# A change to a kernel

A Trainium2 kernel in raw Bass. Each change is traced through the code before it is run; then its result is given, and at the end why.

## The inputs

From the reference program:

~~~python
kernel_name = 'mk_metaformer_d4_conv_nchw256_r4_7f0809'
~~~

The reference program's inputs, by name, type and shape:

~~~text
x: float32 [8, 64, 32, 32]
L0_conv_w_qkv: float32 [768, 64]
L0_conv_w_out: float32 [64, 256]
L0_conv_b_out: float32 [64]
L0_ffn_Wg: float32 [64, 8]
L0_ffn_bg: float32 [8]
L0_ffn_W1: float32 [8, 64, 256]
L0_ffn_b1: float32 [8, 256]
L0_ffn_W2: float32 [8, 256, 64]
L0_ffn_b2: float32 [8, 64]
L1_conv_W: float32 [64, 64]
L1_conv_b: float32 [64]
L1_ffn_gate_w: float32 [64, 8]
L1_ffn_gate_b: float32 [8]
L1_ffn_W1: float32 [8, 64, 128]
L1_ffn_b1: float32 [8, 128]
L1_ffn_W2: float32 [8, 128, 64]
L1_ffn_b2: float32 [8, 64]
L2_conv_ln_w: float32 [64]
L2_conv_ln_b: float32 [64]
L2_conv_skip_scale: float32 [1]
L2_conv_proj_w: float32 [64, 64]
L2_conv_proj_b: float32 [64]
L2_conv_W_in: float32 [8, 66]
L2_conv_conv_w: float32 [48, 1, 3]
L2_conv_conv_b: float32 [48]
L2_conv_dt_bias: float32 [2]
L2_conv_A_log: float32 [2]
L2_conv_D: float32 [2]
L2_conv_rms_w: float32 [16]
L2_conv_W_out: float32 [16, 8]
L2_ffn_Wg: float32 [64, 8]
L2_ffn_bg: float32 [8]
L2_ffn_W1: float32 [8, 64, 256]
L2_ffn_b1: float32 [8, 256]
L2_ffn_W2: float32 [8, 256, 64]
L2_ffn_b2: float32 [8, 64]
L3_conv_w_reduce: float32 [64, 64]
L3_conv_w_span: float32 [9, 64]
L3_conv_gamma: float32 [64]
L3_conv_beta: float32 [64]
L3_ffn_Wr: float32 [64, 8]
L3_ffn_br: float32 [8]
L3_ffn_ln_g: float32 [8, 64]
L3_ffn_ln_b: float32 [8, 64]
L3_ffn_W1: float32 [8, 64, 256]
L3_ffn_b1: float32 [8, 256]
L3_ffn_W2: float32 [8, 256, 64]
L3_ffn_b2: float32 [8, 64]
~~~

## The kernel

This version passes the check below. Parts that the changes do not touch are left out, as marked.

~~~python
from contextlib import ExitStack
import numpy as np
import concourse.bass as bass
from concourse import mybir
FP32 = mybir.dt.float32
I32 = mybir.dt.int32
BF16 = mybir.dt.bfloat16
ALU = mybir.AluOpType
ACT = mybir.ActivationFunctionType
AX = mybir.AxisListType
B, C, S = 8, 64, 1024
R = 2
P = R * C
Q = B // R
T = 512
NT = Q * S // T
E = 8
# ... lines 18 to 21 left out
SPLIT, DM, DIN, DST, NH, HD = 8, 8, 16, 16, 2, 8
CHUNK = 32
NCH = S // CHUNK
SQ4 = P // CHUNK
UNITS4 = 2 * NH
PARTS = 3
# ... lines 28 to 31 left out
TAPS = 3
# ... lines 33 to 37 left out
LN_EPS = 1e-5
ARENA_N = 23600
CREDIT = 4
HIDDEN = {"L0": 2, "L1": 1, "L2": 2, "L3": 2}
def columns():
    sizes = [("ident", P), ("center", P), ("mean64", P), ("ones64", P), ("m_avg", C),
             ("pairs", P), ("heads", P), ("rank", E), ("eps5", 1), ("eps6", 1), ("eps10", 1), ("eps11", 1),
             ("l0_wkT", 256), ("l0_wvT", 256), ("l0_wq", 128), ("l0_woT", 128), ("l0_bo", 1),
             ("l1_wT", C), ("l1_b", C)]
    for name, blocks in HIDDEN.items():
# ... lines 48 to 54 stand in the diff
    at, out = 0, {}
    for name, n in sizes:
        out[name] = (at, n)
# ... lines 58 to 60 left out
class Count:
    def __init__(self, sem):
        self.sem, self.base = sem, 0
    def at(self, n):
        return n + self.base
class Chain:
    def __init__(self, eng, count, start=0):
        self.eng, self.count, self.start, self.n = eng, count, start, 0
# ... lines 69 to 72 left out
def build(nc, x_dram, w_dram, seg_dram, out_dram):
    ctx = ExitStack()
    with ctx:
# ... lines 76 to 78 left out
        def count(name):
            counts.append(Count(ctx.enter_context(nc.semaphore(name))))
            return counts[-1]
# ... lines 82 to 84 left out
        ARENA = sb("ARENA", [P, ARENA_N])
# ... lines 86 to 88 left out
        acc_dram = nc.dram_tensor("scratch_acc", (PARTS, P, S), BF16, kind="Internal").ap()
        eac_dram = nc.dram_tensor("scratch_eac", (P, S), FP32, kind="Internal").ap()
        end_dram = nc.dram_tensor("scratch_end", (P, NCH), FP32, kind="Internal").ap()
        gate_dram = nc.dram_tensor("scratch_g", (len(HIDDEN), NT, R, E, T), FP32, kind="Internal").ap()
        PS = ctx.enter_context(nc.psum_tensor("PS", [P, 8, T], FP32))
        def w(name, lo=0, hi=None, rows=slice(None)):
            at, n = COLS[name]
            return W[rows, at + lo:at + (n if hi is None else hi)]
# ... lines 97 to 105 left out
            def take(self, *shape):
                n = int(np.prod(shape))
                ap = self.room[:, self.used:self.used + n]
                self.used += n
                assert self.used <= self.room.shape[1], self.used
                if len(shape) == 2:
                    ap = ap.rearrange("p (a b) -> p a b", b=shape[1])
                if len(shape) == 3:
                    ap = ap.rearrange("p (a b c) -> p a b c", b=shape[1], c=shape[2])
                return ap
        ROUTED = slice(ARENA_N - Q * S, ARENA_N)
        loaded = count("loaded")
        loaded_rest = count("loaded_rest")
        FIRST = COLS["L0_wg"][0]
# ... lines 120 to 125 stand in the diff
        ln_inverted = count("ln_inverted")
        ln_normed = count("ln_normed")
# ... lines 128 to 178 left out
        c_exp = count("c_exp")
# ... lines 180 to 185 left out
        c_in_x = [count(f"c_in_x{k}") for k in range(2)]
        c_kept = count("c_kept")
        c_kept_b = count("c_kept_b")
        c_kept_c = count("c_kept_c")
# ... lines 190 to 196 stand in the diff
        o_gain = count("o_gain")
        c_mixed = count("c_mixed")
# ... lines 199 to 203 left out
        c_summed = count("c_summed")
        c_xd = count("c_xd")
        c_xs = count("c_xs")
# ... lines 207 to 214 left out
        m_acc = count("m_acc")
        m_bent = count("m_bent")
        m_kept = count("m_kept")
# ... lines 218 to 247 left out
        with nc.Block() as block:
            @block.sync
            def _(sp):
                xv = x_dram.rearrange("(q r) c s -> (r c) q s", r=R)
                for r in range(R):
                    src = x_dram.rearrange("(q r) c s -> r c q s", r=R)[r]
                    sp.dma_start(X[half(r), :].rearrange("c (q s) -> c q s", q=Q), src).then_inc(loaded.sem, 16)
                sp.dma_start(W[:, 0:FIRST], w_dram[:, 0:FIRST]).then_inc(loaded.sem, 16)
                sp.dma_start(W[:, FIRST:], w_dram[:, FIRST:]).then_inc(loaded_rest.sem, 16)
                sp.wait_ge(loaded.sem, CREDIT + 48)
            @block.gpsimd
            def _(pool):
                for c in counts:
                    pool.sem_inc(c.sem, CREDIT)
        for c in counts:
            c.base = CREDIT
        loaded.base += 48
        def tile(buf, t):
# ... lines 266 to 320 stand in the diff
            SQ, LOG, INV, LOG2, INV2 = (a.take(FLY, T) for _ in range(5))
            assert a.used <= ROUTED.start
            with nc.Block() as block:
                @block.tensor
                def _(pe):
                    with pe.Fori(0, NT // FLY) as i:
                        for k in range(FLY):
                            pe.wait_ge(ln_twice.sem, ln_twice.at(i * FLY + (k + 1 - FLY)))
                            nc.tensor.matmul(PS[:, k, :], w("center"), tile(src, i * FLY + k),
                                             start=True, stop=True).then_inc(ln_centered.sem, 1)
                        for k in range(FLY):
                            pe.wait_ge(ln_squared.sem, ln_squared.at(i * FLY + (k + 1)))
                            nc.tensor.matmul(PS[:, FLY + k, :], w("mean64"), SQ[:, k, :],
                                             start=True, stop=True).then_inc(ln_varied.sem, 1)
                @block.scalar
                def _(act):
                    act.preload_act_table_set(LN_EXP)
                    with act.Fori(0, NT // FLY) as i:
                        for k in range(FLY):
                            act.wait_ge(ln_centered.sem, ln_centered.at(i * FLY + (k + 1)))
                            nc.scalar.activation(SQ[:, k, :], PS[:, k, :], ACT.Square)\
                                .then_inc(ln_squared.sem, 1)
                        for k in range(FLY):
# ... lines 344 to 346 left out
                            nc.scalar.activation(LOG2[:, k, :], PS[:, FLY + k, :], ACT.Ln, bias=w("eps10"),
                                                 scale=1.0 + LN_EPS).then_inc(ln_log.sem, 1)
# ... lines 349 to 354 left out
                def _(dve):
                    with dve.Fori(0, NT // FLY) as i:
                        for k in range(FLY):
                            t = i * FLY + k
                            dve.wait_ge(ln_inverted.sem, ln_inverted.at(t * 2 + 2))
                            nc.vector.tensor_tensor(tile(once, t), PS[:, k, :], INV[:, k, :], ALU.mult)\
                                .then_inc(ln_normed.sem, 1)
                            nc.vector.tensor_tensor(tile(twice, t), PS[:, k, :], INV2[:, k, :], ALU.mult)\
                                .then_inc(ln_twice.sem, 1)
# ... lines 364 to 367 left out
        def experts(layer, over_all=False, norms=1, router=None):
            blocks = HIDDEN[layer]
            NB = E * blocks
            NORMS = norms
            renorm = norms == 2
            G = T // TOK
            GR = G * R
            a = Arena()
            XS, H = a.take(2, T), a.take(4, R * T)
# ... lines 377 to 379 left out
            WB, TMP, SUM = a.take(2, E, T), a.take(2, T), a.take(2, T)
            RT = a.take(2, T)
            gates = gate_dram[sorted(HIDDEN).index(layer)]
            SQ, CEN, VAR, INV, NEWT = (a.take(T) if norms else None for _ in range(5))
            L, M, SC, S1, S2, GATE = (a.take(GR, E) for _ in range(6))
            EX, EY = a.take(GR, E + 1), a.take(GR, E + 1)
# ... lines 386 to 444 left out
                def _(pool):
                    def tile_of(t, k):
                        for e in range(1, E):
                            pool.wait_ge(e_scaled.sem, e_scaled.at(t * E + (e + 1)))
                            if e > 1:
                                pool.wait_ge(e_added.sem, e_added.at(t * (E - 1) + (e - 1)))
                            nc.gpsimd.tensor_tensor(SUM[:, k, :], SUM[:, k, :], TMP[:, e % 2, :], ALU.add)\
                                .then_inc(e_added.sem, 1)
                    with pool.Fori(0, NT // 2) as i:
                        for k in range(2):
                            tile_of(i * 2 + k, k)
# ... lines 456 to 458 left out
                    def center(p, k, n):
                        if n:
                            pe.wait_ge(g_taken.sem, g_taken.at(p + 1))
                        else:
                            pe.wait_ge(g_rows.sem, g_rows.at(p))
                        mm(PS[:, SIDE, :], w("center"), XS[:, k, :] if n else tile(X, p),
                           start=True, stop=True).then_inc(ln_centered.sem, 1)
                    def vary(p, k, n):
                        pe.wait_ge(ln_squared.sem, ln_squared.at(p * NORMS + (n + 1)))
                        mm(PS[:, SIDE, :], w("mean64"), SQ, start=True, stop=True).then_inc(ln_varied.sem, 1)
# ... lines 469 to 545 left out
                    def square(p, n):
                        act.wait_ge(ln_taken.sem, ln_taken.at(p * (2 * NORMS) + (2 * n + 1)))
                        f(SQ, CEN, ACT.Square).then_inc(ln_squared.sem, 1)
# ... lines 549 to 722 left out
        def linear_attention():
            a = Arena()
            XIN, PC, PT, XT = a.take(2, S), a.take(2, S), a.take(R, JS, 2 * P), a.take(JS, R, C)
            NM, SUM, GT, CT = a.take(2 * R), a.take(2 * R), a.take(2 * P), a.take(2 * R, P)
# ... lines 727 to 732 left out
                def _(sp):
                    for k in range(2):
                        sp.dma_start(XIN[:, k, :], XN[:, k * S:(k + 1) * S]).then_inc(a_input[k].sem, 16)
                    with sp.Fori(0, Q // 2 - 1) as i:
                        for k in range(2):
                            sp.wait_ge(a_out.sem, a_out.at((i * 2 + k + 1) * 2))
                            sp.dma_start(XIN[:, k, :], XN[:, bass.ds(i * (2 * S) + (k + 2) * S, S)])\
                                .then_inc(a_input[k].sem, 16)
                    sp.wait_ge(loaded_rest.sem, loaded_rest.at(16))
# ... lines 742 to 882 left out
        def similarity():
            a = Arena()
            XS, XH = a.take(2, S), a.take(2, S)
            SQ, RN = a.take(S), a.take(S)
            TT = [a.take(R, JS, C) for _ in range(2)]
            RL, R2 = a.take(R, S), a.take(R, S)
            NB = JS * R
# ... lines 890 to 905 left out
                def _(sp):
                    for k in range(2):
                        sp.dma_start(XS[:, k, :], XN[:, k * S:(k + 1) * S]).then_inc(s_input[k].sem, 16)
                    with sp.Fori(0, Q // 2 - 1) as i:
                        for k in range(2):
                            sp.wait_ge(s_unit.sem, s_unit.at(i * 2 + (k + 1)))
                            sp.dma_start(XS[:, k, :], XN[:, bass.ds(i * (2 * S) + (k + 2) * S, S)])\
                                .then_inc(s_input[k].sem, 16)
# ... lines 914 to 1010 left out
        XBC = [ARENA[:, at:at + 5 * S].rearrange("p (k s) -> p k s", k=5)
               for at in (SCAN_AT + 5 * S, SCAN_AT)]
        ENDS = ARENA[:, ARENA_N - B * NH * NCH:].rearrange("p (b h j) -> p b h j", b=B, h=NH)
# ... lines 1014 to 1017 left out
        QUADS = [slice(g * CHUNK, (g + 1) * CHUNK) for g in range(SQ4)]
# ... lines 1019 to 1026 left out
        def load_ends(sp):
            for g in range(SQ4):
                for s2 in range(2):
                    rows = end_dram[QUADS[g], :].rearrange("(b s h) j -> s b h j", b=B, h=NH)[s2]
# ... lines 1031 to 1039 left out
        def load_growth(sp, b):
            for g in range(SQ4):
                lo = g * CHUNK + b * UNITS4
                src = eac_dram[lo:lo + UNITS4, :].unsqueeze(1).to_broadcast([UNITS4, HD, S])
                sp.dma_start(XBC[b % 2][QUADS[g], 3, :], src).then_inc(c_in_e[b % 2].sem, 16)
        def load_segments(sp, b):
            k = b % 2
            acc = acc_dram.rearrange("k (g b u) s -> k b g u s", g=SQ4, b=B)
            for part in range(PARTS):
                lo = SEG_DYN + part * SQ4
                sp.dma_start(MOVE[lo:lo + SQ4, :, k * S:(k + 1) * S], acc[part, b]).then_inc(c_in_s[k].sem, 16)
                for j in range(SQ4):
                    lo = SEG_AT + (part * SQ4 + j) * UNITS4
                    src = acc[part, b].rearrange("g u (n j t) -> j u n g t", j=SQ4, t=CHUNK)[j]
# ... lines 1054 to 1062 left out
        def mamba_project():
            a = Arena()
            OUT, WC = a.take(4, S), a.take(3 * TAPS, P)
            ABS, EXPA, LN1, POS, A = a.take(S), a.take(S), a.take(S), a.take(S), a.take(1)
            DT, ACC_DT, RESET, TAIL, EAC = a.take(S), a.take(S), a.take(S), a.take(S), a.take(S)
            REST, ENDS = a.take(S), a.take(NCH)
            PART = a.take(PARTS, S // 2).rearrange("p k s -> p (k s)").bitcast(BF16)\
                .rearrange("p (k s) -> p k s", k=PARTS)
            DTT, DDT = ROWS[:, 0:S], ROWS[:, S:2 * S]
            assert a.used <= SCAN_AT + 5 * S
            def chunks(v):
                return v.rearrange("p (j t) -> p j t", t=CHUNK)
            KINDS = (1, 2, 0, 3)
            NK, NU = len(KINDS), len(KINDS) * R
            with nc.Block() as block:
# ... lines 1078 to 1090 stand in the diff
                                n = u * R + r
# ... lines 1092 to 1097 stand in the diff
                            load_growth(sp, 0)
                        if q == 2:
                            for k in range(4):
                                sp.wait_ge(m_stored[k].sem, m_stored[k].at(NU // 4 * 16))
                            load_xbc(sp, 0)
                            load_z(sp, 0)
                    for k in range(4):
                        sp.wait_ge(m_stored[k].sem, m_stored[k].at(Q * NU // 4 * 16))
                @block.gpsimd
                def _(pool):
                    nc.gpsimd.memset(RESET, 1.0).then_inc(m_reset.sem, 1)
                    pool.wait_ge(m_reset.sem, m_reset.at(1))
                    nc.gpsimd.memset(chunks(RESET)[:, :, 0:1], 0.0).then_inc(m_reset.sem, 1)
                @block.tensor
                def _(pe):
                    mm = nc.tensor.matmul
# ... lines 1114 to 1137 left out
                def _(act):
# ... lines 1139 to 1152 left out
                    with act.Fori(0, Q) as q:
                        for u, k in enumerate(KINDS):
                            for r in range(R):
# ... lines 1156 to 1160 left out
                                f(OUT[:, n % 4, :], PS[:, at:at + 2, :].rearrange("p a b -> p (a b)"), ACT.Silu,
                                  bias=w("m_cb", k - 1, k) if k else 0.0).then_inc(m_silu.sem, 1)
                @block.vector
                def _(dve):
# ... lines 1165 to 1172 left out
                    step(v.tensor_scalar(POS, PS[:, 4:6, :].rearrange("p a b -> p (a b)"), w("m_dtb"), 0.0,
                                         ALU.add, ALU.max))
# ... lines 1175 to 1194 left out
                    dve.sem_inc(m_acc.sem, 1)
# ... lines 1196 to 1201 left out
        def fold_gain(dve):
            v, width = nc.vector, HIDDEN["L3"] * 128
            dve.wait_ge(f_shift.sem, f_shift.at(1))
            v.tensor_tensor(w("L3_b1"), w("L3_b1"), PS[:, 0, 0:E * HIDDEN["L3"]], ALU.add).then_inc(f_done.sem, 1)
# ... lines 1206 to 1208 left out
        def mamba_scan():
            a = Arena()
            NB = S // P
# ... lines 1212 to 1218 stand in the diff
            DECAY = a.take(2, NB * DIN, SQ4 + 1)
            GAIN, STATE = a.take(2, DIN * (SQ4 + 1)), a.take(2, DIN * (SQ4 + 1))
# ... lines 1221 to 1225 left out
            SEG, GRAM, MIX, OWN, PAST = 0, 1, 3, 5, 6
            def pieces(v):
                return v.rearrange("p (j u q) -> p j u q", u=UNITS4, q=HD)
            def cells(v):
                return v.rearrange("p (c j) -> p c j", j=SQ4 + 1)
            def whole(t):
                b, n = divmod(t, NB)
                return b, b % 2, slice(n * P, (n + 1) * P)
            with nc.Block() as block:
                @block.sync
                def _(sp):
                    load_scan(sp, 1)
                    for b in range(B):
                        if b + 2 < B:
                            sp.wait_ge(c_seg.sem, c_seg.at((b + 1) * NB))
# ... lines 1241 to 1247 stand in the diff
                        sp.dma_start(yt_dram[b], OUT[:, b % 2, :]).then_inc(c_stored[b % 2].sem, 16)
                        if b + 2 < B:
# ... lines 1250 to 1254 left out
                def _(pool):
                    def early(t):
                        b, k, now = whole(t)
# ... lines 1258 to 1263 left out
                        nc.gpsimd.tensor_copy(BS[:, t % 2, :], XBC[k][:, 1, now]).then_inc(c_kept_b.sem, 1)
# ... lines 1265 to 1268 left out
                        nc.gpsimd.tensor_tensor(pieces(XS[:, t % 2, :]), pieces(XT[:, n, :]),
                                                DDT[:, n * SQ4:(n + 1) * SQ4, b, :].unsqueeze(3)
                                                .to_broadcast([P, SQ4, UNITS4, HD]), ALU.mult).then_inc(c_xs.sem, 1)
                    def weigh(t):
                        b, k, now = whole(t)
                        n = t % NB
                        pool.wait_ge(c_mixed.sem, c_mixed.at(t + 1))
                        places = XD[:, t % 2].rearrange("p j (u c) -> p j u c", c=CHUNK + HD)
                        nc.gpsimd.tensor_tensor(places[:, :, :, 0:HD], pieces(XT[:, n, :]),
                                                DTT[:, n * SQ4:(n + 1) * SQ4, b, :].unsqueeze(3)
                                                .to_broadcast([P, SQ4, UNITS4, HD]), ALU.mult).then_inc(c_xd.sem, 1)
                    def keep_c(t):
                        b, k, now = whole(t)
# ... lines 1282 to 1288 stand in the diff
                        pool.wait_ge(c_past_mm.sem, c_past_mm.at(t + 1))
                        nc.gpsimd.tensor_tensor(SX[:, t % 2, :, :].rearrange("p j (s c) -> p s c j", s=2),
                                                cells(STATE[:, t % 2, :])[:, :, 0:SQ4].unsqueeze(1)
                                                .to_broadcast([P, 2, DIN, SQ4]),
                                                w("m_own").unsqueeze(2).unsqueeze(3).to_broadcast([P, 2, DIN, SQ4]),
                                                ALU.mult).then_inc(c_carryx.sem, 1)
                    def spread(b):
                        if b > 1:
                            pool.wait_ge(c_carried.sem, c_carried.at((b - 1) * NB))
                        for h in range(NH):
                            out = DECAY[:, b % 2, :].rearrange("p (n h q) j -> p h n q j", h=NH, q=HD)[:, h]
                            nc.gpsimd.tensor_copy(out[:, :, :, 1:],
                                                  ENDS[:, b, h, :].rearrange("p (n j) -> p n j", j=SQ4).unsqueeze(2)
                                                  .to_broadcast([P, NB, HD, SQ4])).then_inc(c_decay.sem, 1)
                    def gate(t):
                        b, k, now = whole(t)
                        if t % NB == 0:
                            pool.wait_ge(c_in_z[k].sem, c_in_z[k].at((b // 2 + 1) * 16))
# ... lines 1307 to 1316 stand in the diff
                        if t:
                            mask(t - 1)
                        if t + 1 < STEPS:
# ... lines 1320 to 1333 left out
                def _(act):
                    f = nc.scalar.activation
                    act.preload_act_table_set(LN_EXP)
                    def expand(t):
                        b, k, now = whole(t)
# ... lines 1339 to 1345 left out
                    def bend(t):
                        act.wait_ge(c_seg.sem, c_seg.at(t + 1))
                        if t > 1:
                            act.wait_ge(c_kept.sem, c_kept.at(t - 1))
                        f(L[:, t % 2, :], PS[:, SEG, :], ACT.Exp).then_inc(c_exp.sem, 1)
                    def take(t):
                        act.wait_ge(c_states.sem, c_states.at(t + 1))
                        if t > 1:
                            act.wait_ge(c_carried.sem, c_carried.at(t - 1))
# ... lines 1355 to 1376 stand in the diff
                    def turn(t):
                        b, k, now = whole(t)
                        if t % NB == 0:
                            dve.wait_ge(c_in_b[k].sem, c_in_b[k].at((b // 2 + 1) * 16))
                            dve.wait_ge(c_in_x[k].sem, c_in_x[k].at((b // 2 + 1) * 16))
# ... lines 1382 to 1386 left out
                        v.transpose(ARENA[:, at:at + 2 * gap].rearrange("p (k s) -> p k s", k=2)[:, :, 0:P],
                                    XBC[k][:, 1::-1, now]).then_inc(c_turned.sem, 1)
                    def carry(t):
                        b, n = divmod(t, NB)
                        state = PS[:, OWN, 0:P].rearrange("p (j s c) -> p s c j", s=2, c=DIN)
                        gain = cells(GAIN[:, t % 2, :])
# ... lines 1393 to 1399 left out
                        v.scalar_tensor_tensor(gain[:, :, 1:], state[:, 1], w("m_own", 1, 2), gain[:, :, 1:],
                                               ALU.mult, ALU.add).then_inc(c_taken.sem, 1)
# ... lines 1402 to 1406 left out
                        dve.wait_ge(c_taken.sem, c_taken.at(t + 1))
                        v.tensor_tensor_scan(STATE[:, t % 2, :],
                                             DECAY[:, b % 2, n * DIN:(n + 1) * DIN, :].rearrange("p c j -> p (c j)"),
                                             GAIN[:, t % 2, :], 0.0, ALU.mult, ALU.add).then_inc(c_carried.sem, 1)
                    def keep(t):
                        k = t % 2
                        dve.wait_ge(c_exp.sem, c_exp.at(t + 1))
                        dve.wait_ge(c_gram.sem, c_gram.at(t + 1))
                        dve.wait_ge(c_mixed.sem, c_mixed.at(t + 1))
                        v.tensor_tensor(M[:, k, :].rearrange("p (s h t) -> p s h t", s=2, h=NH),
                                        L[:, k, :].rearrange("p (s h t) -> p s h t", s=2, h=NH),
                                        PS[:, GRAM + k, 0:2 * P].rearrange("p (s t) -> p s t", s=2)
                                        .unsqueeze(2).to_broadcast([P, 2, NH, P]), ALU.mult).then_inc(c_kept.sem, 1)
                    def total(t):
                        b, k, now = whole(t)
                        if t % NB == 0:
                            dve.wait_ge(c_in_e[k].sem, c_in_e[k].at((b // 2 + 1) * (SQ4 * 16)))
                            if b > 1:
                                dve.wait_ge(c_stored[k].sem, c_stored[k].at(b // 2 * 16))
                        dve.wait_ge(c_past_mm.sem, c_past_mm.at(t + 3))
# ... lines 1427 to 1437 stand in the diff
                        if t + 1 < STEPS:
                            turn(t + 1)
                        carry(t)
                        keep(t)
                    for t in range(STEPS - 3, STEPS):
# ... lines 1443 to 1445 left out
                def _(pe):
                    mm = nc.tensor.matmul
# ... lines 1448 to 1451 left out
                    def gram(k):
                        for t in SLOTS:
                            for g in QUADS:
                                last = mm(PS[g, GRAM + k, 0:2 * P].rearrange("p (s t) -> p s t", s=2)[:, :, t],
                                          BS[g, k, t], CE[g, k, :, t], start=True, stop=True)
                        last.then_inc(c_gram.sem, 1)
                    def states(k):
                        for t in SLOTS:
                            for g in QUADS:
                                last = mm(PS[g, OWN, t], BT[g, 1 - k, t], XS[g, k, t], start=True, stop=True)
                        last.then_inc(c_states.sem, 1)
                    def past(k):
                        for j, t in enumerate(SLOTS):
                            for g in QUADS:
# ... lines 1466 to 1491 stand in the diff
                                past(k)
                                mix(k)
                    pe.wait_ge(c_kept.sem, c_kept.at(STEPS))
                    pe.wait_ge(c_kept_c.sem, c_kept_c.at(STEPS))
                    pe.wait_ge(c_summed.sem, c_summed.at(STEPS - 2))
# ... lines 1497 to 1500 left out
        def mamba_gate():
            a = Arena()
            G, SQ = a.take(2, R, S), a.take(2, R, S)
# ... lines 1504 to 1507 left out
            with nc.Block() as block:
                @block.sync
                def _(sp):
                    for q in range(Q):
                        if q > 1:
                            sp.wait_ge(o_squared.sem, o_squared.at((q - 1) * R))
                            sp.wait_ge(o_out.sem, o_out.at(q - 1))
                        for r in range(R):
                            sp.dma_start(G[:, q % 2, r, :], yt_dram[q * R + r]).then_inc(o_input[q % 2].sem, 16)
                @block.tensor
                def _(pe):
                    mm = nc.tensor.matmul
# ... lines 1520 to 1545 left out
                def _(act):
                    f = nc.scalar.activation
                    act.preload_act_table_set(LN_EXP)
                    def square(q):
                        k = q % 2
                        act.wait_ge(o_input[k].sem, o_input[k].at((q // 2 + 1) * (R * 16)))
                        if q > 1:
                            act.wait_ge(o_mean.sem, o_mean.at(q - 1))
                        for r in range(R):
                            f(SQ[:, k, r, :], G[:, k, r, :], ACT.Square).then_inc(o_squared.sem, 1)
# ... lines 1556 to 1581 left out
        def mamba_output():
            FLY = 4
            with nc.Block() as block:
                @block.tensor
                def _(pe):
                    with pe.Fori(0, NT // FLY) as i:
                        for k in range(FLY):
                            t = i * FLY + k
                            pe.wait_ge(p_done.sem, p_done.at(t + 1 - FLY))
                            nc.tensor.matmul(PS[:, k, :], w("m_proj"), tile(XN, t), start=True, stop=True)\
                                .then_inc(p_out.sem, 1)
                @block.vector
                def _(dve):
                    with dve.Fori(0, NT // FLY) as i:
                        for k in range(FLY):
                            t = i * FLY + k
                            dve.wait_ge(p_out.sem, p_out.at(t + 1))
                            nc.vector.scalar_tensor_tensor(tile(X, t), PS[:, k, :], w("m_projb"), tile(X, t),
                                                           ALU.add, ALU.add).then_inc(p_done.sem, 1)
        def involution():
            a = Arena()
            RR, RN = a.take(Q * S), a.take(Q * S)
            XP = a.take(2, PAD * PAD).rearrange("p k (a b) -> p k a b", b=PAD)
            TMP, SUM, OSUM, OTMP = a.take(5, T), a.take(2, T), a.take(T), a.take(T)
            TOTAL, NEGM, SS, SD, SCALE, SHIFT, VAR = (a.take(1) for _ in range(7))
# ... lines 1607 to 1609 left out
                def _(pe):
                    mm = nc.tensor.matmul
                    for t in range(NT):
                        last = mm(PS[:, t, :], w("i_wr"), XN[:, t * T:(t + 1) * T], start=True, stop=True)
                    last.then_inc(b_reduced.sem, 1)
                    for src, done in ((TOTAL, 1), (SS, 2)):
                        pe.wait_ge(b_total.sem, b_total.at(done))
                        mm(PS[:, 0, 0:1], w("pairs"), src, start=True, stop=True).then_inc(b_moment.sem, 1)
# ... lines 1618 to 1645 left out
                def _(pool):
                    nc.gpsimd.memset(XP, 0.0).then_inc(b_cleared.sem, 1)
            OWN = (2, 4, 7)
# ... lines 1649 to 1663 left out
                def _(pe):
                    with pe.Fori(0, Q) as q:
                        for h in range(2):
                            for tap in range(WIN3):
                                n = h * WIN3 + tap
                                pe.wait_ge(i_scaled.sem, i_scaled.at(q * (2 * WIN3) + (n - 3)))
                                nc.tensor.matmul(PS[:, n % 6, :], w("i_ws", tap * P, (tap + 1) * P),
                                                 RN[:, bass.ds(q * S + h * T, T)], start=True, stop=True)\
                                    .then_inc(i_kern.sem, 1)
# ... lines 1673 to 1736 left out
        with nc.Block() as block:
            @block.sync
            def _(sp):
                for r in range(R):
                    dst = out_dram.rearrange("(q r) c s -> r c q s", r=R)[r]
                    sp.dma_start(dst, X[half(r), :].rearrange("c (q s) -> c q s", q=Q))\
                        .then_inc(loaded.sem, 16)
                sp.wait_ge(loaded.sem, loaded.at(32))
def packed(inputs):
# ... lines 1746 to 1748 left out
    def put(name, a, rows=slice(None)):
        at, n = COLS[name]
        W[rows, at:at + n] = a.reshape(a.shape[0], n)
# ... lines 1752 to 1793 left out
    win = _np.stack([diagonal(m["W_in"][:, k * DIN:(k + 1) * DIN], SPLIT) for k in range(4)], 1)
    put("m_win", both(win))
    cw = _np.tile(m["conv_w"].reshape(3, 1, DIN, TAPS).transpose(0, 3, 1, 2), (1, 1, SPLIT, 1))
    put("m_cw", _np.tile(cw.reshape(1, -1), (P, 1)))
    put("m_cb", _np.tile(m["conv_b"].reshape(3, DIN).T, (SPLIT, 1)))
    wdt = _np.zeros((R, SPLIT, DM, Q, SPLIT // 2, B, 2, NH), _np.float32)
    for q in range(Q):
        for r in range(R):
            for s in range(SPLIT):
                wdt[r, s, :, q, s // 2, q * R + r, s % 2] = m["W_in"][:, 4 * DIN:]
# ... lines 1804 to 1810 stand in the diff
    put("m_skip", _np.tile(m["skip_scale"][:, None], (P, 1)))
    put("m_proj", diagonal(m["proj_w"], R))
    put("m_projb", both(m["proj_b"][:, None]))
    put("i_wr", diagonal(f["L3_conv_w_reduce"].T, R))
    put("i_ws", _np.stack([diagonal(_np.repeat(f["L3_conv_w_span"][k][:, None], C, 1), R)
# ... lines 1816 to 1829 left out
    for part in range(PARTS):
# ... lines 1831 to 1853 left out
~~~

## The check

Each version is built for the chip and then run in the instruction-level simulator with its race detector on. The run must end, and the outputs must be finite and agree with the reference within bounds. A version can fail by a data race, a semaphore race, a deadlock, NaN or inf, wrong values, a read of memory that it has not written, or a refusal by the build. The simulator fills memory that was never written with NaN and refuses most reads of bytes that still belong to an earlier tile.

## Change 1, to the kernel above

~~~diff
--- before.py
+++ after.py
@@ -48,7 +48,7 @@
         sizes += [(name + "_wg", R * E), (name + "_bg", E), (name + "_w1", E * blocks * 128),
                   (name + "_w2", E * blocks * C), (name + "_b1", E * blocks), (name + "_b2", E)]
     sizes += [("m_lnw", 1), ("m_lnb", 1), ("m_win", 4 * P), ("m_cw", TAPS * 3 * P),
-              ("m_cb", 3), ("m_wdt", Q * P), ("m_dtb", 1), ("m_alog", 1), ("m_skipx", CHUNK), ("m_own", 2),
+              ("m_cb", 3), ("m_wdt", Q * P), ("m_dtb", 1), ("m_alog", 1), ("m_skipd", 1), ("m_own", 2),
               ("m_rms", 1), ("m_wout", C), ("m_skip", 1), ("m_proj", P), ("m_projb", 1),
               ("i_wr", P), ("i_ws", WIN3 * P), ("i_gamma", 1), ("i_beta", 1),
               ("l3_g", E), ("l3_b", E)]
@@ -120,6 +120,9 @@
         stored = count("stored")
         ln_centered = count("ln_centered")
         ln_squared = count("ln_squared")
+        ln_even = count("ln_even")
+        ln_odd = count("ln_odd")
+        ln_copied = count("ln_copied")
         ln_varied = count("ln_varied")
         ln_log = count("ln_log")
         ln_scaled = count("ln_scaled")
@@ -190,7 +193,7 @@
         c_zero = count("c_zero")
         c_taken = count("c_taken")
         c_half = count("c_half")
-        c_xf = count("c_xf")
+        c_skipped = count("c_skipped")
         c_gated = count("c_gated")
         c_turned = count("c_turned")
         c_in_z = [count(f"c_in_z{k}") for k in range(2)]
@@ -266,55 +269,95 @@
             return buf[:, bass.ds(t * T, T)]
         def layer_norm(dst, src, eps, affine=None, gain=1.0):
             a = Arena()
-            FLY = 4
-            SQ, LOG, INV, NRM = (a.take(FLY, T) for _ in range(4))
+            CB, VB = 5, 3
+            LEAD = 2
+            SB = 4
+            SQ, LOG, INV, NRM = a.take(SB, T), a.take(VB, T), a.take(VB, T), a.take(VB, T)
+            COPY = a.take(NT // 2, T)
+            def skewed(lead, first, second):
+                for t in range(NT + lead):
+                    if t < NT:
+                        first(t)
+                    if t >= lead:
+                        second(t - lead)
             with nc.Block() as block:
                 @block.tensor
                 def _(pe):
-                    with pe.Fori(0, NT // FLY) as i:
-                        for k in range(FLY):
-                            pe.wait_ge(ln_normed.sem, ln_normed.at(i * FLY + (k + 1 - FLY)))
-                            nc.tensor.matmul(PS[:, k, :], w("center"), tile(src, i * FLY + k),
-                                             start=True, stop=True).then_inc(ln_centered.sem, 1)
-                        for k in range(FLY):
-                            pe.wait_ge(ln_squared.sem, ln_squared.at(i * FLY + (k + 1)))
-                            nc.tensor.matmul(PS[:, FLY + k, :], w("mean64"), SQ[:, k, :],
-                                             start=True, stop=True).then_inc(ln_varied.sem, 1)
+                    def center(t):
+                        if t >= CB:
+                            pe.wait_ge(ln_scaled.sem, ln_scaled.at(t - CB + 1))
+                        nc.tensor.matmul(PS[:, t % CB, :], w("center"), tile(src, t),
+                                         start=True, stop=True).then_inc(ln_centered.sem, 1)
+                    def vary(t):
+                        done = ln_odd if t % 2 else ln_even
+                        pe.wait_ge(done.sem, done.at(t // 2 + 1))
+                        if t >= VB:
+                            pe.wait_ge(ln_log.sem, ln_log.at(t - VB + 1))
+                        nc.tensor.matmul(PS[:, CB + t % VB, :], w("mean64"), SQ[:, t % SB, :],
+                                         start=True, stop=True).then_inc(ln_varied.sem, 1)
+                    skewed(LEAD, center, vary)
                 @block.scalar
                 def _(act):
                     act.preload_act_table_set(LN_EXP)
-                    with act.Fori(0, NT // FLY) as i:
-                        for k in range(FLY):
-                            act.wait_ge(ln_centered.sem, ln_centered.at(i * FLY + (k + 1)))
-                            nc.scalar.activation(SQ[:, k, :], PS[:, k, :], ACT.Square)\
-                                .then_inc(ln_squared.sem, 1)
-                        for k in range(FLY):
-                            act.wait_ge(ln_varied.sem, ln_varied.at(i * FLY + (k + 1)))
-                            nc.scalar.activation(LOG[:, k, :], PS[:, FLY + k, :], ACT.Ln, bias=w(eps), scale=gain)\
-                                .then_inc(ln_log.sem, 1)
-                        for k in range(FLY):
-                            act.wait_ge(ln_log.sem, ln_log.at(i * FLY + (k + 1)))
-                            nc.scalar.activation(INV[:, k, :], LOG[:, k, :], ACT.Exp, scale=-0.5)\
-                                .then_inc(ln_inverted.sem, 1)
+                    def square(t):
+                        if t % 2 == 0:
+                            act.wait_ge(ln_centered.sem, ln_centered.at(t + 1))
+                            if t >= SB:
+                                act.wait_ge(ln_varied.sem, ln_varied.at(t - SB + 1))
+                            nc.scalar.activation(SQ[:, t % SB, :], PS[:, t % CB, :], ACT.Square)\
+                                .then_inc(ln_even.sem, 1)
+                    def log(t):
+                        act.wait_ge(ln_varied.sem, ln_varied.at(t + 1))
+                        if t >= VB:
+                            act.wait_ge(ln_inverted.sem, ln_inverted.at(t - VB + 1))
+                        nc.scalar.activation(LOG[:, t % VB, :], PS[:, CB + t % VB, :], ACT.Ln, bias=w(eps), scale=gain)\
+                            .then_inc(ln_log.sem, 1)
+                    def exp(t):
+                        act.wait_ge(ln_log.sem, ln_log.at(t + 1))
+                        if t >= VB:
+                            act.wait_ge(ln_scaled.sem, ln_scaled.at(t - VB + 1))
+                        nc.scalar.activation(INV[:, t % VB, :], LOG[:, t % VB, :], ACT.Exp, scale=-0.5)\
+                            .then_inc(ln_inverted.sem, 1)
+                    def invert(t):
+                        log(t)
+                        exp(t)
+                    skewed(LEAD, square, invert)
                 @block.vector
                 def _(dve):
-                    with dve.Fori(0, NT // FLY) as i:
-                        for k in range(FLY):
-                            dve.wait_ge(ln_inverted.sem, ln_inverted.at(i * FLY + (k + 1)))
-                            if affine is None:
-                                nc.vector.tensor_tensor(tile(dst, i * FLY + k), PS[:, k, :], INV[:, k, :],
-                                                        ALU.mult).then_inc(ln_normed.sem, 1)
-                            else:
-                                nc.vector.tensor_tensor(NRM[:, k, :], PS[:, k, :], INV[:, k, :],
-                                                        ALU.mult).then_inc(ln_scaled.sem, 1)
-                                dve.wait_ge(ln_scaled.sem, ln_scaled.at(i * FLY + (k + 1)))
-                                nc.vector.tensor_scalar(tile(dst, i * FLY + k), NRM[:, k, :], w(affine[0]),
-                                                        w(affine[1]), ALU.mult, ALU.add)\
-                                    .then_inc(ln_normed.sem, 1)
-            for c in (ln_centered, ln_squared, ln_varied, ln_log, ln_inverted, ln_normed):
+                    def square(t):
+                        if t % 2:
+                            dve.wait_ge(ln_centered.sem, ln_centered.at(t + 1))
+                            nc.vector.tensor_copy(COPY[:, t // 2, :], PS[:, t % CB, :]).then_inc(ln_copied.sem, 1)
+                            if t >= SB:
+                                dve.wait_ge(ln_varied.sem, ln_varied.at(t - SB + 1))
+                            dve.wait_ge(ln_copied.sem, ln_copied.at(t // 2 + 1))
+                            nc.vector.tensor_tensor(SQ[:, t % SB, :], PS[:, t % CB, :], COPY[:, t // 2, :], ALU.mult)\
+                                .then_inc(ln_odd.sem, 1)
+                    def scale(t):
+                        dve.wait_ge(ln_inverted.sem, ln_inverted.at(t + 1))
+                        if affine is None:
+                            nc.vector.tensor_tensor(tile(dst, t), PS[:, t % CB, :], INV[:, t % VB, :],
+                                                    ALU.mult).then_inc(ln_scaled.sem, 1)
+                        else:
+                            if t >= VB:
+                                dve.wait_ge(ln_normed.sem, ln_normed.at(t - VB + 1))
+                            nc.vector.scalar_tensor_tensor(NRM[:, t % VB, :], PS[:, t % CB, :], w(affine[0]),
+                                                           INV[:, t % VB, :], ALU.mult, ALU.mult)\
+                                .then_inc(ln_scaled.sem, 1)
+                    skewed(LEAD, square, scale)
+                if affine:
+                    @block.gpsimd
+                    def _(pool):
+                        for t in range(NT):
+                            pool.wait_ge(ln_scaled.sem, ln_scaled.at(t + 1))
+                            nc.gpsimd.tensor_scalar(tile(dst, t), NRM[:, t % VB, :], w(affine[1]), None,
+                                                    ALU.add).then_inc(ln_normed.sem, 1)
+            for c in (ln_centered, ln_varied, ln_log, ln_inverted, ln_scaled):
                 c.base += NT
+            for c in (ln_even, ln_odd, ln_copied):
+                c.base += NT // 2
             if affine:
-                ln_scaled.base += NT
+                ln_normed.base += NT
         def layer_norm_twice(once, twice, src):
             a = Arena()
             FLY = 4
@@ -1078,13 +1121,6 @@
                 @block.sync
                 def _(sp):
                     load_constants(sp)
-                    sp.wait_ge(m_acc.sem, m_acc.at(9))
-                    for part in range(PARTS):
-                        sp.dma_start(acc_dram[part], PART[:, part, :]).then_inc(m_kept.sem, 16)
-                    sp.wait_ge(m_bent.sem, m_bent.at(2))
-                    sp.dma_start(eac_dram, EAC).then_inc(m_kept.sem, 16)
-                    sp.wait_ge(m_acc.sem, m_acc.at(14))
-                    sp.dma_start(end_dram, ENDS).then_inc(m_kept.sem, 16)
                     for q in range(Q):
                         for u, k in enumerate(KINDS):
                             for r in range(R):
@@ -1092,6 +1128,12 @@
                                 sp.wait_ge(m_silu.sem, m_silu.at(q * NU + (n + 1)))
                                 sp.dma_start(scratch[k][q * R + r], OUT[:, n % 4, :]).then_inc(m_stored[n % 4].sem, 16)
                         if q == 0:
+                            sp.wait_ge(m_acc.sem, m_acc.at(14))
+                            for part in range(PARTS):
+                                sp.dma_start(acc_dram[part], PART[:, part, :]).then_inc(m_kept.sem, 16)
+                            sp.dma_start(eac_dram, EAC).then_inc(m_kept.sem, 16)
+                            sp.dma_start(end_dram, ENDS).then_inc(m_kept.sem, 16)
+                        if q == 1:
                             sp.wait_ge(m_kept.sem, m_kept.at((PARTS + 2) * 16))
                             load_ends(sp)
                             load_segments(sp, 0)
@@ -1212,7 +1254,7 @@
             STEPS = B * NB
             OUT = a.take(2, S)
             L, M = a.take(2, T), a.take(2, T)
-            BS, CS, XS, XF = (a.take(2, P) for _ in range(4))
+            BS, CS, XS, YD = (a.take(2, P) for _ in range(4))
             XD = a.take(2, SQ4, UNITS4 * (CHUNK + HD))
             CE = a.take(2, 2, P)
             SX = a.take(2, SQ4, 2 * DIN)
@@ -1241,7 +1283,7 @@
                             load_segments(sp, b + 2)
                             sp.wait_ge(c_lateral.sem, c_lateral.at((b + 1) * NB * 2))
                             sp.wait_ge(c_turned.sem, c_turned.at((b + 1) * NB))
-                            sp.wait_ge(c_xf.sem, c_xf.at((b + 1) * NB))
+                            sp.wait_ge(c_skipped.sem, c_skipped.at((b + 1) * NB))
                             sp.wait_ge(c_kept_c.sem, c_kept_c.at((b + 1) * NB))
                             load_xbc(sp, b + 2)
                         sp.wait_ge(c_gated.sem, c_gated.at((b + 1) * NB))
@@ -1282,7 +1324,6 @@
                         if t % NB == 0:
                             pool.wait_ge(c_in_c[k].sem, c_in_c[k].at((b // 2 + 1) * 16))
                         pool.wait_ge(c_past_mm.sem, c_past_mm.at(t + 1))
-                        pool.wait_ge(c_xf.sem, c_xf.at(t + 1))
                         nc.gpsimd.tensor_copy(CS[:, t % 2, :], XBC[k][:, 2, now]).then_inc(c_kept_c.sem, 1)
                     def mask(t):
                         pool.wait_ge(c_carried.sem, c_carried.at(t + 1))
@@ -1307,10 +1348,10 @@
                         pool.wait_ge(c_summed.sem, c_summed.at(t + 1))
                         nc.gpsimd.tensor_tensor(OUT[:, k, now], OUT[:, k, now], XBC[k][:, 4, now], ALU.mult)\
                             .then_inc(c_gated.sem, 1)
-                    for dst in (M, XD, SX, CS, XF, DECAY):
+                    for dst in (M, XD, SX, CS, DECAY):
                         nc.gpsimd.memset(dst, 0.0).then_inc(c_zero.sem, 1)
                     early(0)
-                    pool.wait_ge(c_zero.sem, c_zero.at(6))
+                    pool.wait_ge(c_zero.sem, c_zero.at(5))
                     pool.wait_ge(c_ends.sem, c_ends.at(SQ4 * 2 * 16))
                     spread(0)
                     for t in range(STEPS):
@@ -1355,22 +1396,13 @@
                         state = PS[:, OWN, 0:P].rearrange("p (j s c) -> p s c j", s=2, c=DIN)
                         f(cells(GAIN[:, t % 2, :])[:, :, 1:], state[:, 0], ACT.Copy, scale=w("m_own", 0, 1))\
                             .then_inc(c_half.sem, 1)
-                    def keep_x(t):
-                        b, k, now = whole(t)
-                        if t % NB == 0:
-                            act.wait_ge(c_in_x[k].sem, c_in_x[k].at((b // 2 + 1) * 16))
-                        act.wait_ge(c_mixed.sem, c_mixed.at(t + 1))
-                        f(XF[:, t % 2, :], XBC[k][:, 0, now], ACT.Copy).then_inc(c_xf.sem, 1)
                     expand(0)
-                    act.wait_ge(c_zero.sem, c_zero.at(6))
+                    act.wait_ge(c_zero.sem, c_zero.at(5))
                     for t in range(STEPS):
                         if t + 1 < STEPS:
                             expand(t + 1)
                         bend(t)
                         take(t)
-                        if t:
-                            keep_x(t - 1)
-                    keep_x(STEPS - 1)
                 @block.vector
                 def _(dve):
                     v = nc.vector
@@ -1427,11 +1459,16 @@
                         v.tensor_tensor(OUT[:, k, now], PS[:, PAST + t % 2, 0:P], XBC[k][:, 3, now],
                                         ALU.mult).then_inc(c_past.sem, 1)
                         dve.wait_ge(c_mixed.sem, c_mixed.at(t + 3))
+                        if t > 1:
+                            dve.wait_ge(c_summed.sem, c_summed.at(t - 1))
+                        v.scalar_tensor_tensor(YD[:, t % 2, :], XBC[k][:, 0, now], w("m_skipd"),
+                                               PS[:, MIX + t % 2, 0:P], ALU.mult, ALU.add).then_inc(c_skipped.sem, 1)
                         dve.wait_ge(c_past.sem, c_past.at(t + 1))
-                        v.tensor_tensor(OUT[:, k, now], PS[:, MIX + t % 2, 0:P], OUT[:, k, now],
+                        dve.wait_ge(c_skipped.sem, c_skipped.at(t + 1))
+                        v.tensor_tensor(OUT[:, k, now], YD[:, t % 2, :], OUT[:, k, now],
                                         ALU.add).then_inc(c_summed.sem, 1)
                     turn(0)
-                    dve.wait_ge(c_zero.sem, c_zero.at(6))
+                    dve.wait_ge(c_zero.sem, c_zero.at(5))
                     for t in range(STEPS):
                         if t > 2:
                             total(t - 3)
@@ -1466,26 +1503,22 @@
                                 last = mm(PS[g, PAST + k, t], SX[g, k, j, :], CS[g, k, t], start=True, stop=True)
                         last.then_inc(c_past_mm.sem, 1)
                     def mix(k):
-                        for g in QUADS:
-                            mm(PS[g, MIX + k, 0:P], w("m_skipx", rows=g), XF[g, k, :], start=True, stop=False)
                         for j, t in enumerate(SLOTS):
                             for u in range(UNITS4):
                                 for g in QUADS:
                                     last = mm(PS[g, MIX + k, t], XD[g, k, j, u * CHUNK:(u + 1) * CHUNK],
                                               M[g, k, u * P + j * CHUNK:u * P + (j + 1) * CHUNK],
-                                              start=False, stop=j == SQ4 - 1 and u == UNITS4 - 1)
+                                              start=u == 0, stop=u == UNITS4 - 1)
                         last.then_inc(c_mixed.sem, 1)
-                    pe.wait_ge(c_zero.sem, c_zero.at(6))
+                    pe.wait_ge(c_zero.sem, c_zero.at(5))
                     pe.wait_ge(c_const.sem, c_const.at(6 * 16))
+                    pe.wait_ge(c_xs.sem, c_xs.at(1))
                     with pe.Fori(0, B // 2) as pair:
                         with pe.Fori(0, NB) as i:
                             for k in range(2):
                                 t = pair * (2 * NB) + i * 2 + k
-                                pe.wait_ge(c_exp.sem, c_exp.at(t))
-                                pe.wait_ge(c_xs.sem, c_xs.at(t + 1))
-                                pe.wait_ge(c_kept.sem, c_kept.at(t - 1))
+                                pe.wait_ge(c_taken.sem, c_taken.at(t))
                                 pe.wait_ge(c_kept_c.sem, c_kept_c.at(t - 1))
-                                pe.wait_ge(c_taken.sem, c_taken.at(t))
                                 segment(i * (2 * P) + k * P)
                                 gram(k)
                                 states(k)
@@ -1804,7 +1837,7 @@
     put("m_wdt", wdt.reshape(P, Q * P))
     put("m_dtb", _np.tile(m["dt_bias"][:, None], (P // NH, 1)))
     put("m_alog", _np.tile(m["A_log"][:, None], (P // NH, 1)))
-    put("m_skipx", _np.tile(_np.diag(_np.tile(_np.repeat(m["D"], HD), 2)), (SQ4, 1)))
+    put("m_skipd", _np.tile(_np.repeat(m["D"], HD), 2 * SQ4)[:, None])
     put("m_own", (p[:, None] // DST % 2 == _np.arange(2)).astype(_np.float32))
     put("m_rms", _np.tile(m["rms_w"][:, None], (SPLIT, 1)))
     put("m_wout", diagonal(m["W_out"], SPLIT))
~~~

### Trace

1. Inventory, in diff order.
- Columns: `m_skipx` (32 wide) becomes `m_skipd` (1 wide).
- Semaphores: `ln_even`, `ln_odd`, `ln_copied` are added, and `c_xf` becomes `c_skipped`.
- `layer_norm`: five center banks, three variance banks, SBUF rings SQ/LOG/INV/NRM, COPY, and a GpSimd affine stage.
- `mamba_project`: the DMAs of PART, EAC, ENDS move after q=0 and the loads to q=1. The `m_acc.at(9)` and `m_bent.at(2)` waits go.
- `mamba_scan`: XF becomes YD, `keep_x` goes, and `c_zero` counts 5.
- `total` gains a fused skip. `mix` loses the skip matmul and changes `start`.
- The PE loop loses the `c_exp`, `c_xs`, `c_kept` waits and gains one `c_xs.at(1)` before the loop.
- `packed`: `m_skipd` is put.

2. layer_norm, PSUM. NT = 4·1024/512 = 8. Center uses banks 0–4 and variance banks 5–7. `center(5)` waits for `ln_scaled` 1, so `scale(0)` has read bank 0. `center(7)` waits for 3, which is `scale(2)`. Does ACT's or DVE's square still read the bank? `scale(t)` waits for `ln_inverted`, which follows log, vary and the square, so no. `vary(3)` waits for `ln_log` 1 before rewriting bank 5. Even squares are on ACT and odd on DVE, in different banks.

3. layer_norm, SBUF and operands. SQ slot t%4 waits for `ln_varied.at(t-3)`, LOG for `ln_inverted.at(t-2)`, INV for `ln_scaled.at(t-2)`, NRM for `ln_normed.at(t-2)`; each names the reader of the old contents. COPY has 4 slots for 4 odd tiles. Could the DVE product take two PSUM inputs? The Trainium skill's PSUM page says the second would read as zeros; COPY is SBUF, so this is legal. GpSimd reads NRM and W and writes dst, with no PSUM operand. The arena use is 8704 elements of 23600.

4. layer_norm, progress and bases. PE issues center 0, 1, 2, vary 0, center 3, vary 1, center 4, vary 2, center 5. ACT does square 0, square 2, invert 0; DVE does square 1, scale 0, square 3, scale 1, scale 2, square 5. `center(5)` needs `scale(0)`, which needs only vary 0. `center(7)` needs `scale(2)`, which precedes DVE's wait for tile 7. No cycle. Bases: five counters add 8, even/odd/copied add 4, and `ln_normed` adds 8 only with affine, matching the increments.

5. mamba_project. Is EAC complete without `m_bent.at(2)`? SP has by then waited for the q=0 `m_silu` increments, issued in ACT's `Fori`. If the bent activations are in the ACT lines before it (1139–1152, left out), ACT's strict FIFO covers them; `m_acc.at(14)` also remains. The loads at q=1 still wait for `m_kept` at 5·16 = 80. The printed lines show no fault.

6. Skip value. `m_skipx` was a diagonal of `repeat(D, HD)` tiled twice, in each 32-row quadrant. `m_skipd` repeats those 16 values 8 times, giving 128 rows, so x·D per partition is the same product. XBC slot 0 is loaded before `turn(t)`'s `c_in_x` wait, earlier on DVE. SP waits for `c_skipped.at((b+1)*NB)` before reloading it. YD slot t%2 waits for `c_summed.at(t-1)`, the sum of t-2, and the sum waits for `c_skipped.at(t+1)`. The fused op has one PSUM input.

7. mix flags. For one quadrant and one j, u = 0 starts and u = 1, 2, 3 accumulate before j+1 starts. The start at j+1 clears the written bits of the whole bank and quadrant, but j's columns are finished and keep their data. That closes.

8. `c_zero`: the memset list now has M, XD, SX, CS, DECAY, five entries, and every waiter asks for 5.

9. PE loop. At step t PE runs segment, gram, states for t, then past and mix for t-2. The remaining waits are `c_taken.at(t)` and `c_kept_c.at(t-1)`. DVE's order per step is `total(t-3)`, `turn(t+1)`, `carry(t)`, `keep(t)`. So `c_taken.at(t)`, from `carry(t-1)`, follows `keep(t-2)` and `total(t-4)`: it covers the removed `c_kept.at(t-1)` and the PAST and MIX readers. ACT runs `expand(t)`, `bend(t-1)`, `take(t-1)`. `carry(t-1)` reads the gain that `take` writes, so a wait on `c_half` (left out) would cover `c_exp.at(t)`.

10. What covers the removed `c_xs.at(t + 1)`? `states(k)` reads `XS[g, k, t]` and `gram(k)` reads `BS`, both written by GpSimd's `early(t)`. Pool's loop prints `if t: mask(t - 1)` and then `if t + 1 < STEPS:`, whose body is left out; with `early(0)` before the loop, it is evidently `early(t+1)`. PE has no wait for SX, so `keep_c(t-2)` must follow `mask(t-2)` in pool iteration t-1, after `early(t)`. Then for t = 2, `c_kept_c.at(1)` implies `early(2)`; for t = 33, `c_kept_c.at(32)` implies `early(33)`; for t = 63 likewise.

11. First trips. At t = 0 the new `c_xs.at(1)` covers `early(0)`. At t = 1 the waits are `c_taken.at(1)` and `c_kept_c.at(0)`. The second asks only for the base value and is met at once. Does `c_taken.at(1)` imply `early(1)`? `carry(0)` follows `turn(1)`, states(0) and `take(0)`. `early(1)` itself consumes XT from `turn(1)`, so it runs beside `carry(0)`, after it in dependence on nothing shown. `spread(0)` and the memsets precede `early(1)` on pool, so waits on `c_decay` or `c_zero` do not help. No printed line orders the write of XS[:, 1] and BS[:, 1] before PE's step 1 reads; unseen waits in `carry` or `turn` might.

12. Weighing. Layer norm, the skip and the flags close. The uncovered place is PE's second trip, where slot 1 of XS and BS is read with `c_xs` at 2 no longer demanded. A race detector reports it whichever side is faster; if XS slot 1 is still unwritten it is also a read of old bytes. The forecast is a data race, tempered by left-out waits in `turn` and `carry`.

Verdict before the run: it fails with a data race (chance of passing: 45 in 100).

### Result

The version failed with a data race.

~~~text
RaceCondition: Single-core race (core 0)
READ(ARENA) without proper synchronization with prior op WRITE(ARENA) which is Pool instruction #141, but this READ is only synchronized with Pool instructions through #138.
Prior Instruction I-5993 :  PL TensorCopy out=[dt.float32@ARENA_set+4224:[[23600, 128], [1, 128]]] in=[dt.float32@ARENA_set+19120:[[23600, 128], [1, 128]]]  update:S[c_kept_b]++1
Current Instruction I-9249 :  PE Matmult out=[dt.float32@PS_set+1024:[[4096, 32], [128, 2], [1, 32]]] in=[dt.float32@ARENA_set+6656:[[23600, 32], [128, 2], [1, 32]], dt.float32@ARENA_set+4224:[[23600, 32], [1, 32]]] start_tensor_calc=True stop_tensor_calc=True tile_size=(32, 32) tile_position=(0, 0) 
~~~

## Trying a fix

Step 11 found it. Pool #141 writes BS slot 1 (+4224), with `c_kept_b`, in `early(1)`; PE's `gram(1)` reads it at t = 1. Pool #138 is `early(0)`'s XS write, counted by `c_xs.at(1)`. Restoring `c_xs.at(t + 1)` in the loop covers both tiles.

~~~diff
--- before.py
+++ after.py
@@ -1513,5 +1513,4 @@
                     pe.wait_ge(c_zero.sem, c_zero.at(5))
                     pe.wait_ge(c_const.sem, c_const.at(6 * 16))
-                    pe.wait_ge(c_xs.sem, c_xs.at(1))
                     with pe.Fori(0, B // 2) as pair:
                         with pe.Fori(0, NB) as i:
@@ -1519,4 +1518,5 @@
                                 t = pair * (2 * NB) + i * 2 + k
                                 pe.wait_ge(c_taken.sem, c_taken.at(t))
+                                pe.wait_ge(c_xs.sem, c_xs.at(t + 1))
                                 pe.wait_ge(c_kept_c.sem, c_kept_c.at(t - 1))
                                 segment(i * (2 * P) + k * P)
~~~

`early(t)` writes BS before XS, so `c_xs.at(t + 1)` orders both before `gram` and `states`, on every trip. The passing kernel held this same wait, and Pool alone raises the count in order, so deadlock or a semaphore race is unlikely. The dropped `c_exp` and `c_kept` waits rest on `c_taken`, likely through a left-out `c_half` wait. The new skip, the `mix` flags and later races remain untested and carry the remaining risk. Chance of passing: 88 in 100.

The patched version passed the check.

The run confirms that the restored wait removes the reported race and uncovers no second fault in this check; it was not run on a chip. The patch cures the fault and gives up one part of the change, the loop without a `c_xs` wait. The forecast's "likely through a left-out `c_half` wait" guesses at a left-out line, and for `c_kept` it is false: `keep(t-2)` precedes `carry(t-1)` in DVE's printed loop.

## Why change 1 failed

The rule is the Trainium skill's, in its architecture overview: engines run independently and synchronize only through semaphores. Before the change, the loop's `pe.wait_ge(c_xs.sem, c_xs.at(t + 1))` asked for 2 on the second trip, and Pool posts that only after both of `early(1)`'s writes. A chip could read stale BS bytes if PE arrived first; not run there.

The trace in hindsight. The verdict was right, and step 11 decided it: `c_kept_c.at(0)` is "met at once" and nothing printed orders `early(1)` before PE's second trip. It named XS and BS; the message names BS only, and XS is likely exposed the same way.

Step 4 is false in "needs only vary 0": `scale(0)` also queues behind DVE's `square(1)`, needing center 1, and `invert(0)` behind ACT's `square(2)`, needing center 2. Both are issued before `center(5)`, so no cycle follows. Step 2's "in different banks" is false as written: tiles t and t + 5 share a bank, such as tile 0 squared on ACT and tile 5 on DVE, both in bank 0; the `ln_scaled` wait before `center(t + 5)` keeps them apart.

Step 1 leaves out one removed wait, `c_xf.at(t + 1)` in `keep_c`; it held the copy into CS until the XF copy was done, and XF is gone.

Steps 5, 9 and 10 rest on left-out lines (the `act` body, `c_half`, the pool loop), as does step 11's "consumes XT from `turn(1)`". The failing run settles that no unseen wait covered the second trip. The patched version's pass does not test step 10, because its wait covers the later trips too.

To carry over. When a per-step wait is replaced by one wait before the loop plus a lagging semaphore, check every trip on which the lagging wait asks for its base value or less. Here `c_kept_c.at(t - 1)` does so at t = 0 and t = 1, and the one wait before the loop covers only t = 0.
